# A change to a kernel

A Trainium2 kernel in raw Bass. Each change is traced through the code before it is run; then its result is given, and at the end why.

## The inputs

The reference program's inputs, by name, type and shape:

~~~text
L0_attn_hidden_states: float32 [4, 256, 512]
L0_attn_Wq: float32 [4096, 512]
L0_attn_Wk: float32 [1024, 512]
L0_attn_Wv: float32 [1024, 512]
L0_attn_Wo: float32 [512, 4096]
L0_attn_Wg: float32 [4096, 512]
L0_attn_Win: float32 [32, 512]
L0_attn_dt_bias: float32 [32]
L0_attn_A_log_bias: float32 [32]
L0_attn_gnorm_w: float32 [128]
L0_ffn_router_weight: float32 [64, 512]
L0_ffn_router_bias: float32 [64]
L0_ffn_expert_bias: float32 [64, 512]
L1_attn_in_proj_w: float32 [18560, 512]
L1_attn_conv_w: float32 [10240, 1, 4]
L1_attn_conv_b: float32 [10240]
L1_attn_dt_bias: float32 [128]
L1_attn_A_log: float32 [128]
L1_attn_D: float32 [128]
L1_attn_norm_w: float32 [8192]
L1_attn_out_proj_w: float32 [512, 8192]
L1_ffn_A: float32 [64, 16, 512]
L1_ffn_B: float32 [64, 512, 16]
L1_ffn_Wr: float32 [64, 512]
~~~

## The kernel

This version passes the check below. Parts that the changes do not touch are left out, as marked.

~~~python
from contextlib import ExitStack, contextmanager
import numpy as np
import concourse.bass as bass
from concourse import mybir
F32, F32R, BF16 = mybir.dt.float32, mybir.dt.float32r, mybir.dt.bfloat16
ALU = mybir.AluOpType
ACT = mybir.ActivationFunctionType
AX = mybir.AxisListType
ds = bass.ds
P = 128
NB, SEQ, HID = 4, 256, 512
TOK = NB * SEQ
NT = TOK // P
KC = HID // P
SLAB = 512
HALF = TOK // 2
EPS = 1e-5
HEAD = 32
H0, KV0, D0 = 32, 8, 128
REP0 = H0 // KV0
H1, P1, N1, G1 = 128, 64, 128, 8
INTER = H1 * P1
GH1 = H1 // G1
HH1 = GH1 // 2
NE = 64
# ... lines 26 to 43 left out
def joined(nc, K):
    with ExitStack() as K.mem:
        K.block = K.mem.enter_context(nc.Block())
        yield
class Core:
    pass
def build(nc, d, out):
    K = Core()
    with ExitStack() as ctx:
        K.sems = []
        def sem(name):
            s = ctx.enter_context(nc.semaphore(name))
            K.sems.append(s)
            return s
        def sb(name, shape, dt=F32):
            return ctx.enter_context(nc.sbuf_tensor(name, shape, dt))
        K.X = sb("X", [P, NT, HID])
        K.XTH = sb("XTH", [P, KC, TOK], F32R)
        K.XTL = sb("XTL", [P, KC, TOK], F32R)
        K.SH = [sb(f"slab_hi{i}", [P, KC, SLAB], F32R) for i in range(2)]
        K.SL = [sb(f"slab_lo{i}", [P, KC, SLAB], F32R) for i in range(2)]
        K.RAW = [sb(f"slab_raw{i}", [P, SLAB]) for i in range(KC)]
        K.ident = sb("ident", [P, P])
        K.st6 = sb("stats", [P, NT, 6])
        K.mv = sb("mean_var", [P, NT, 2])
        K.rstd = sb("rstd", [P, NT])
        K.mhalf = sb("minus_half", [P, NT])
        def bank(name):
            return ctx.enter_context(nc.psum_tensor(name, [P, SLAB], F32))
        K.PJ = [bank("proj0"), bank("proj1")]
        K.PT = bank("turned")
        K.PD = bank("decay")
        K.PY = bank("core_y")
        K.PO = bank("core_o")
        K.raw_loaded = [sem(f"raw_loaded{c}") for c in range(KC)]
        K.hi_done, K.lo_done = sem("hi_done"), sem("lo_done")
        K.unit_done = sem("unit_done")
        K.y_ready, K.turned = sem("y_ready"), sem("turned")
        K.ot_hi, K.ot_lo = sem("ot_hi"), sem("ot_lo")
        K.slab = K.unit = K.tile = 0
        S = {n: sem(n) for n in SEMS}
        K.S = S
# ... lines 86 to 106 stand in the diff
    + [f"{n}_{v}" for v in "01" for n in ("dt_ld", "dt_a", "dt_v", "dt_T", "dt_c", "dt_st")]
    + [f"{n}_{v}" for v in "01" for n in ("rt_ld", "rt_a", "rt_v", "rt_T", "rt_x", "rt_g")]
    + ["at_ld", "at_rows", "at_ra", "at_rope", "at_sum", "at_qh", "at_vT", "at_v", "at_vTT", "at_xc", "at_pair", "at_e", "at_m",
       "at_mask", "at_y", "at_th", "at_gate", "at_yg", "at_sq", "at_ss", "at_p", "at_x", "at_rl"]
    + ["bc_ld", "bc_w", "bc_a", "bc_tap", "bc_cm", "bc_st0", "bc_st1", "bc_st2", "bc_st3"]
    + ["mx_ld", "mx_bc", "mx_row0", "mx_row1", "mx_row2", "mx_row3", "mx_cut", "mx_a", "mx_tap", "mx_th", "mx_cm", "mx_hsT", "mx_pt", "mx_hs",
       "mx_pof", "mx_cb", "mx_bt", "mx_e", "mx_m", "mx_xc", "mx_hd", "mx_xd", "mx_y", "mx_yb",
       "mx_to", "mx_gth", "mx_gate", "mx_q", "mx_rs", "mx_acc0", "mx_acc1", "mx_x", "mx_p", "mx_sum", "mx_rl"]
    + ["ad_gate", "ad_st"]
)
def load_chunk(K, sp, n, c, src, width=SLAB):
    sp.wait_ge(K.lo_done, HEAD + KC * n + c - (KC - 1))
    sp.dma_start(K.RAW[c][:, 0:width], src).then_inc(K.raw_loaded[c], 16)
def split_hi(nc, K, act, n, par, c, last_unit, width=SLAB, scale=1.0):
# ... lines 121 to 127 left out
def split_lo(nc, K, dve, n, par, c, width=SLAB, scale=None):
# ... lines 129 to 135 left out
    op.then_inc(K.lo_done, 1)
def unit(nc, K, pe, par, parts, wait_slab=None, wait_tile=None):
    if wait_slab is not None:
        pe.wait_ge(K.lo_done, HEAD + KC * (wait_slab + 1))
    if wait_tile is not None:
        pe.wait_ge(K.ot_lo, HEAD + wait_tile + 1)
    to = K.PJ[par] if isinstance(par, int) else par
    for c in range(KC):
        ah, al, bh, bl = parts(c)
        nc.tensor.matmul(to[:, 0:bh.shape[-1]], al, bh, start=(c == 0), stop=False)
        nc.tensor.matmul(to[:, 0:bh.shape[-1]], ah, bl, start=False, stop=False)
        mm = nc.tensor.matmul(to[:, 0:bh.shape[-1]], ah, bh, start=False, stop=(c == KC - 1))
    mm.then_inc(K.unit_done, 1)
def channel_parts(K, slot, block, half):
    def parts(c):
        a, b = slice(block * P, block * P + P), slice(half * HALF, half * HALF + HALF)
        return K.SH[slot][:, c, a], K.SL[slot][:, c, a], K.XTH[:, c, b], K.XTL[:, c, b]
    return parts
# ... lines 154 to 162 left out
def turn_tile(nc, K, pe, m, src, free, count, bank=None):
# ... lines 164 to 169 left out
def tile_hi(nc, K, act, m, t, out_unit, bank=None):
# ... lines 171 to 174 left out
def tile_lo(nc, K, dve, m, t, bank=None):
# ... lines 176 to 180 left out
    S = K.S
# ... lines 182 to 217 left out
def norm_phase(nc, K, v, src, stats_made):
    S = K.S
    stats, aggr, rs, xn, xnT, xh, xl = (S[f"{n}_{v}"] for n in ("stats", "aggr", "rs", "xn", "xnT", "xh", "xl"))
    N, U = K.slab, K.unit
    mem = K.mem
# ... lines 223 to 225 left out
    block = K.block
# ... lines 227 to 314 left out
def decay_phase(nc, K, d, sums, dtk, turned):
    S = K.S
    ld, av, vv, tt, cc, st = (S[f"{n}_0"] for n in ("dt_ld", "dt_a", "dt_v", "dt_T", "dt_c", "dt_st"))
    N, U = K.slab, K.unit
    mem = K.mem
    def sb(name, shape, dt=F32):
        return mem.enter_context(nc.sbuf_tensor(f"{name}_0", shape, dt))
# ... lines 322 to 327 left out
    block = K.block
    @block.sync
    def _(sp):
# ... lines 331 to 334 left out
        for b in range(NB):
            sp.dma_start(sums[b].rearrange("c (h i) -> h c i", i=P),
                         G[b * H0:(b + 1) * H0, :].rearrange("h (c i) -> h c i", i=P)).then_inc(st, 16)
        sp.wait_ge(st, HEAD + 16 * NB)
    @block.tensor
    def _(pe):
        pe.wait_ge(S["xl_a"], HEAD + NT)
        for half in range(2):
            unit(nc, K, pe, half, channel_parts(K, N % 2, 0, half), wait_slab=N)
# ... lines 344 to 349 left out
    def _(act):
# ... lines 351 to 364 left out
        for k, (dst, bank, sign) in enumerate(((dtk, K.PT, 1.0), (turned[0], K.PD, 1.0), (turned[1], K.PO, -1.0))):
            act.wait_ge(tt, HEAD + k + 1)
            nc.scalar.activation(dst[:, :, :].rearrange("p (b i) h -> p i b h", i=2),
                                 bank[:, 0:2 * P].rearrange("p (i b h) -> p i b h", i=2, b=NB), ACT.Copy, scale=sign).then_inc(cc, 1)
# ... lines 369 to 401 left out
def attention_phase(nc, K, d, sums, dtk, upto, left):
    S = K.S
    N, U, T = K.slab, K.unit, K.tile
# ... lines 405 to 415 left out
    with ExitStack() as mem:
        def sb(name, shape, dt=F32):
            return mem.enter_context(nc.sbuf_tensor(f"at_{name}", shape, dt))
# ... lines 419 to 429 left out
        K.XTB = [PS[0], PS[1], PS[0], PS[1]]
# ... lines 431 to 434 left out
        GT = [sb(f"gate{i}", [P, SLAB]) for i in range(GRING)]
        SQ = [sb(f"sq{i}", [P, SLAB]) for i in range(2)]
        ss = [sb(f"ss{i}", [P, REP0]) for i in range(2)]
        rinv = [sb(f"rinv{i}", [P, REP0]) for i in range(2)]
        gnorm = sb("gnorm", [P, 1])
# ... lines 440 to 446 stand in the diff
            kind, i = units[s]
            return k[:, i * HALF:(i + 1) * HALF] if kind == "k" else q[:, i % 4, (i // 4) * HALF:(i // 4 + 1) * HALF]
        def load_slab(sp, n, kind, g, c):
            if kind == 0:
                load_chunk(K, sp, n, c, d["w_kv"][ds(g, 1), :, c, :].rearrange("g p n -> (g p) n"), 256)
            else:
                w = d[{1: "w_q", 2: "w_g", 3: "w_o"}[kind]]
                load_chunk(K, sp, n, c, w[ds(g, 1), :, c, :].rearrange("g p n -> (g p) n"))
        @block.sync
        def _(sp):
# ... lines 457 to 459 left out
            def round_(g, last):
# ... lines 461 to 466 left out
                for b in range(NB):
                    for it in range(2):
                        src = sums[b, it:it + 1, ds(REP0 * P * g, REP0 * P)].broadcast_to([P, REP0 * P])
                        sp.dma_start(GB[b][:, it, :, :].rearrange("p h n -> p (h n)"), src).then_inc(S["at_rows"], 16)
# ... lines 471 to 484 left out
        def _(pe):
# ... lines 486 to 494 left out
            def product(g, t):
# ... lines 496 to 508 left out
                mm.then_inc(S["at_y"], 1)
            def round_(g, last):
                n, m = N + 4 * g, T + NT * g
                for s, (kind, i) in enumerate(units):
                    if last:
                        for t in XT_AT.get(s, ()):
                            if t < 2:
                                pe.wait_ge(S["at_m"], HEAD + PAIRS * KV0)
# ... lines 517 to 544 left out
                    else:
                        pe.wait_ge(S["at_x"], HEAD + NT * g + pi + 1 - back)
                    slot, w = (N + slab_of[kind]) % 2, n + slab_of[kind]
                    if kind in "kv":
                        unit(nc, K, pe, s % 2, channel_parts(K, slot, int(kind == "v"), i), wait_slab=w)
                    elif kind == "q":
                        unit(nc, K, pe, s % 2, channel_parts(K, slot, i % 4, i // 4), wait_slab=w)
                    elif kind == "g":
                        unit(nc, K, pe, s % 2, token_parts(K, slot, i), wait_slab=w)
                    else:
                        unit(nc, K, pe, s % 2, output_parts(K, slot, i), wait_slab=w, wait_tile=m + i)
# ... lines 556 to 565 left out
        def _(act):
            act.wait_ge(S["at_ld"], HEAD + 48)
            def round_(g, last):
                n, u, m = N + 4 * g, U + SLOTS * g, T + NT * g
                for s, (kind, i) in enumerate(units):
# ... lines 571 to 582 left out
                    if r in YSLOT:
                        t = YSLOT.index(r)
                        act.wait_ge(S["at_y"], HEAD + NT * g + t + 1)
                        act.wait_ge(S["at_ss"], HEAD + NT * g + t - 1)
                        nc.scalar.activation(SQ[t % 2][:, :], K.PY[:, :], ACT.Square).then_inc(S["at_sq"], 1)
# ... lines 588 to 609 left out
                    if kind == "v":
                        act.wait_ge(K.unit_done, HEAD + u + s + 1)
                        act.wait_ge(S["at_vTT"], HEAD + 2 * g)
                        nc.scalar.activation(vT[:, i * HALF:(i + 1) * HALF], K.PJ[s % 2][:, :], ACT.Copy).then_inc(S["at_vT"], 1)
                    elif kind == "g":
                        act.wait_ge(K.unit_done, HEAD + u + s + 1)
                        act.wait_ge(K.turned, HEAD + m + before(i) + 1)
                        nc.scalar.activation(GT[i % GRING][:, :], K.PJ[s % 2][:, :], ACT.Tanh, scale=0.5).then_inc(S["at_th"], 1)
# ... lines 618 to 624 left out
        def _(dve):
            dve.wait_ge(S["at_ld"], HEAD + 48)
            def round_(g, last):
                n, u, m = N + 4 * g, U + SLOTS * g, T + NT * g
                for s, (kind, i) in enumerate(units):
# ... lines 630 to 671 left out
                    elif kind == "o":
                        dve.wait_ge(K.unit_done, HEAD + u + s + 1)
                        nc.vector.tensor_tensor(K.X[:, i, :], K.PJ[s % 2][:, :], K.X[:, i, :], ALU.add).then_inc(S["at_x"], 1)
                        if last:
                            dve.wait_ge(S["at_x"], HEAD + NT * g + i + 1)
                            stream_stats(nc, K, i, S["stats_b"])
                            tile_aggr(nc, K, dve, "b", i)
                    if last:
                        for t in XN_AT.get(s, ()):
                            if t == 0:
                                dve.wait_ge(S["at_rope"], HEAD + 10 * KV0)
# ... lines 683 to 688 left out
        def _(pool):
            def round_(g, last):
                m = T + NT * g
                for s, (kind, i) in enumerate(units):
# ... lines 693 to 715 left out
                    for t in range(NT):
                        if YSLOT[t] - 2 == r:
                            pool.wait_ge(S["at_v"], HEAD + 2 * g + t // 4 + 1)
                            pool.wait_ge(S["at_y"], HEAD + (NT * g + (t - 2 if t % 2 == 0 else t - 3)))
                            alone(pool)
                            nc.gpsimd.tensor_tensor(XC[t % 4][:, :, :], V[:, t:t + 1, :].broadcast_to([P, REP0, D0]),
                                                    bc(dtk[:, t, ds(REP0 * g, REP0)], [P, REP0, D0]), ALU.mult).then_inc(S["at_xc"], 1)
# ... lines 723 to 738 left out
def adapter_router(nc, K, d, block, mem, gates, room, XN, XTB, XT_PREV, room_read, room_reads):
    S = K.S
    av, vv, tt, xs = (S[f"{n}_1"] for n in ("rt_a", "rt_v", "rt_T", "rt_x"))
    N, U = K.slab, K.unit
    def sb(name, shape, dt=F32):
        return mem.enter_context(nc.sbuf_tensor(f"rt1_{name}", shape, dt))
# ... lines 745 to 753 left out
    def _(pe):
        for half in range(2):
            for t in (4 + 2 * half, 5 + 2 * half):
                tile_xt_turn(nc, K, pe, "d", t, XN[t % 4], XTB[t], XT_PREV[t])
            if half == 0:
                pe.wait_ge(S["mx_acc1"], HEAD + NT * G1 - 1)
                pe.wait_ge(S["xl_d"], HEAD + NT // 2)
            else:
                pe.wait_ge(S["mx_acc1"], HEAD + NT * G1)
                pe.wait_ge(S["xl_d"], HEAD + NT)
            unit(nc, K, pe, half, channel_parts(K, N % 2, 0, half), wait_slab=N)
# ... lines 765 to 770 left out
    def _(act):
        def scores(half):
            act.wait_ge(K.unit_done, HEAD + U + half + 1)
            nc.scalar.activation(scT[:, half * HALF:(half + 1) * HALF], K.PJ[half][:, :], ACT.Copy).then_inc(av, 1)
# ... lines 775 to 789 left out
    def _(dve):
# ... lines 791 to 825 left out
        step(nc.vector.tensor_tensor(gates, R1, bc(rs[:, :], [P, NT, NE]), ALU.mult))
    K.slab += 1
    K.unit += 2
def conv_start(nc, act, acc, bankp, cw3, cb, inc):
    nc.scalar.activation(acc[:, :], bankp[:, :], ACT.Identity, bias=cb, scale=cw3).then_inc(inc, 1)
def conv_taps(nc, dve, acc, bankp, taps, tap, count):
    a = acc[:, :].rearrange("p (b n) -> p b n", b=2)
    x = bankp[:, :].rearrange("p (b n) -> p b n", b=2)
    for k in range(1, 4):
        if k > 1:
# ... lines 836 to 841 stand in the diff
    DTS, BC = R + 1, R + 2
    u_dt = [U + 3, U + 8]
    mem = K.mem
    def u_bc(u):
        return U + 4 + u + (u >= 4)
    def sb(name, shape, dt=F32):
        return mem.enter_context(nc.sbuf_tensor(f"md_{name}", shape, dt))
    XNB, XNC = ([sb(f"xn{i}_{v}", [P, HID]) for i in range(4)] for v in "bc")
    ve = sb("var_eps", [P, NT])
    rbias, EB, scT = sb("router_bias", [P, 1]), sb("expert_bias", [P, HID]), sb("scores_T", [P, TOK])
    LG, E, R1, R2 = (sb(n, [P, NT, NE]) for n in ("scores", "exp", "rest", "rest2"))
# ... lines 853 to 859 left out
    acc = [sb(f"acc{i}", [P, HALF]) for i in range(4)]
    E0, E1 = (mem.enter_context(nc.psum_tensor(f"md_bank{i}", [P, SLAB], F32)) for i in range(2))
    block = K.block
    rld, rav, rvv, rtt, rxs, rgn = (S[f"{n}_0"] for n in ("rt_ld", "rt_a", "rt_v", "rt_T", "rt_x", "rt_g"))
    ld, av, vv, tt, cc, st = (S[f"{n}_1"] for n in ("dt_ld", "dt_a", "dt_v", "dt_T", "dt_c", "dt_st"))
    XTB = K.XTB[0:4] + [K.PY, K.PO, K.PD, K.PY]
    XTB_PREV = [0, 0, 0, 0, 4, 4, 4, 5]
    XTC = [E0, E1, K.PJ[0], K.PJ[1], K.PD, K.PT, K.PD, K.PT]
    XTC_PREV = [0, 0, 0, 0, 0, 0, 5, 6]
    SCB = [K.PT, E0]
    RTB = [E1, K.PJ[1]]
    MIX = [K.PY, K.PO, K.PD, K.PT]
    RING = [K.PJ[1], E0, E1, K.PY, K.PO, K.PJ[0]]
# ... lines 873 to 888 stand in the diff
        load(0)
        load(1)
        for u in range(32):
# ... lines 892 to 897 left out
            k = u // 8
            sp.dma_start(scratch[k * SLAB + (u % 4) * P:k * SLAB + (u % 4 + 1) * P, (u // 4 % 2) * HALF:(u // 4 % 2 + 1) * HALF],
                         acc[u % 4][:, :]).then_inc(S[f"bc_st{u % 4}"], 16)
# ... lines 901 to 906 stand in the diff
            tile_xt_turn(nc, K, pe, "b", t, XNB[t % 4], XTB[t], XTB_PREV[t])
        def turn_c(t):
            tile_xt_turn(nc, K, pe, "c", t, XNC[t % 4], XTC[t], XTC_PREV[t])
# ... lines 910 to 920 left out
        def mix(h):
            pe.wait_ge(rav, HEAD + (4, 12)[h])
            pe.wait_ge(rld, HEAD + 48)
            if h == 0:
                pe.wait_ge(S["xl_b"], HEAD + NT)
            for t in range(4 * h, 4 * h + 4):
                if h:
                    pe.wait_ge(rxs, HEAD + t - 3)
                rows = slice((t % 2) * NE, (t % 2 + 1) * NE)
                nc.tensor.matmul(MIX[t % 4][:, :], wT[rows, (t // 2) * P:(t // 2 + 1) * P], EB[rows, :],
                                 start=True, stop=True).then_inc(rtt, 1)
        def dt_unit(h):
# ... lines 933 to 935 left out
            unit(nc, K, pe, K.PJ[0], channel_parts(K, DTS % 2, 0, h), wait_slab=DTS)
        def turn(src, ready, bank, ats):
            pe.wait_ge(vv, HEAD + ready)
# ... lines 939 to 944 stand in the diff
        scores_turn(0)
        turn_b(6)
        turn_b(7)
        pe.wait_ge(S["xl_b"], HEAD + NT)
        unit(nc, K, pe, K.PJ[1], channel_parts(K, R % 2, 0, 1), wait_slab=R)
# ... lines 950 to 958 left out
        for u in range(32):
# ... lines 960 to 981 left out
            elif u >= 6:
                pe.wait_ge(S["bc_tap"], HEAD + 3 * (u - 5))
            unit(nc, K, pe, RING[u % 6], channel_parts(K, (BC + u // 8) % 2, u % 4, u // 4 % 2), wait_slab=BC + u // 8)
    @block.gpsimd
    def _(pool):
# ... lines 987 to 1017 left out
        def lows(n):
            for c in range(KC):
                pool.wait_ge(K.hi_done, HEAD + KC * n + c + 1)
                alone(pool)
                nc.gpsimd.tensor_tensor(K.SL[n % 2][:, c, :], K.RAW[c][:, :], K.SH[n % 2][:, c, :].bitcast(F32),
                                        ALU.subtract).then_inc(K.lo_done, 1)
# ... lines 1024 to 1044 left out
    def _(act):
# ... lines 1046 to 1049 left out
        def scores(h):
            act.wait_ge(K.unit_done, HEAD + U + h + 1)
            nc.scalar.activation(scT[:, h * HALF:(h + 1) * HALF], K.PJ[h][:, :], ACT.Identity, bias=rbias[:, :]).then_inc(rav, 1)
# ... lines 1053 to 1067 left out
        def z_half(h):
            act.wait_ge(K.unit_done, HEAD + u_dt[h])
            nc.scalar.activation(z[:, h * HALF:(h + 1) * HALF], K.PJ[0][:, :], ACT.Identity, bias=bias[:, :]).then_inc(av, 1)
# ... lines 1071 to 1074 left out
        act.wait_ge(rld, HEAD + 48)
# ... lines 1076 to 1095 left out
        for u in range(33):
# ... lines 1097 to 1106 left out
            if u < 32:
                act.wait_ge(K.unit_done, HEAD + u_bc(u))
                act.wait_ge(S[f"bc_st{u % 4}"], HEAD + 16 * (u // 4))
                blk = first_block + 4 * k + u % 4
                conv_start(nc, act, acc[u % 4], RING[u % 6], K.CW[:, blk:blk + 1, 3], K.CB[:, blk:blk + 1], S["bc_a"])
            if u > 0:
                act.wait_ge(S["bc_tap"], HEAD + 3 * u)
                nc.scalar.activation(acc[(u - 1) % 4][:, :], acc[(u - 1) % 4][:, :], ACT.Silu, scale=2.0).then_inc(S["bc_cm"], 1)
# ... lines 1115 to 1132 left out
            if u == R_AT:
                act.wait_ge(tt, HEAD + 5)
                nc.scalar.activation(to_end[:, :, :].rearrange("p b h -> p (b h)"), K.PT[:, :], ACT.Exp, scale=-1.0).then_inc(cc, 1)
                act.wait_ge(cc, HEAD + 4)
                nc.scalar.activation(from_start[:, :, :], upto[:, 1::2, :], ACT.Exp).then_inc(cc, 1)
    @block.vector
    def _(dve):
# ... lines 1140 to 1192 left out
        def taps(u):
            k = u // 8
            blk = first_block + 4 * k + u % 4
            dve.wait_ge(S["bc_a"], HEAD + u + 1)
            conv_taps(nc, dve, acc[u % 4], RING[u % 6], [K.CW[:, blk:blk + 1, i] for i in range(3)], S["bc_tap"], 3 * u)
# ... lines 1198 to 1220 left out
        nc.vector.tensor_scalar(K.CB[:, :], K.CB[:, :], 0.5, None, ALU.mult).then_inc(S["bc_w"], 1)
# ... lines 1222 to 1268 left out
def mixer_phase(nc, K, d, sums, scratch, dtk, upto, less, from_start, to_end, out):
    S = K.S
    N, U, T = K.slab, K.unit, K.tile
# ... lines 1272 to 1279 left out
    HW = HH1 * P1
    POOL_SILU = 6
    COLS = 4
    gain = 1.0 / (INTER // G1)
    XT_PREV = [0, 0, 0, 1, 2, 3, 4, 5]
    XN_AT = {OFF + 12: (0, 1), OFF + 13: (2, 3), OFF + 14: (4,), OFF + 15: (5,)}
    XT_AT = {OFF + 14: (0, 1), OFF + 15: (2, 3)}
# ... lines 1287 to 1299 stand in the diff
        CBM = sb("CBM", [P, NT, P])
        CBO = sb("CBO", [P, NB, P])
        acc = [sb(f"acc{i}", [P, HALF]) for i in range(3)]
        th = sb("th", [P, HALF])
        M = [sb(f"m{i}", [P, 4, P]) for i in range(4)]
        XCH = [sb(f"xch{i}", [P, HH1, P1]) for i in range(2)]
        XD = [sb(f"xd{i}", [P, HH1, P1]) for i in range(2)]
        TO = sb("to", [P, HW])
        HD = [sb(f"hd{i}", [P, HW]) for i in range(2)]
        acc.append(HD[1])
        TH = [th, TO]
# ... lines 1311 to 1323 stand in the diff
        def _(sp):
            def slab(q, j):
# ... lines 1326 to 1341 stand in the diff
                for s in range(2):
                    q = 2 * g + s
                    if s == 0:
                        sp.wait_ge(K.unit_done, HEAD + U + 2 * SLOTS * g)
                        sp.dma_start(BT[:, :], scratch[ds(g * P, P), :]).then_inc(S["mx_bc"], 16)
# ... lines 1347 to 1360 stand in the diff
            group(G1 - 1, True)
        @block.tensor
        def _(pe):
            def product(q, s, t):
# ... lines 1365 to 1368 left out
                if t == 0:
                    pe.wait_ge(S["mx_tap"], HEAD + 3 * NT * (q + 1))
                for h in range(HH1):
# ... lines 1372 to 1376 left out
                if t % 2:
                    pe.wait_ge(S["mx_xd"], HEAD + NB * q + b + 1)
                    pe.wait_ge(S["mx_to"], HEAD + NB * q + b)
                    nc.tensor.matmul(K.PO[:, :], CBO[:, b, :], XD[b % 2][:, :, :], start=True, stop=True).then_inc(S["mx_pof"], 1)
            def half(g, s, last):
                q = 2 * g + s
                n, m = N + 3 * q, T + NT * q
                for sl, (kind, i) in enumerate(units):
# ... lines 1385 to 1388 left out
                    if r in TURN:
                        t = TURN.index(r)
                        free, count = (K.ot_lo, m + t - 1) if t >= 2 else (S["mx_hs"], NT * q + 8)
                        if last and s == 1 and t == 7:
                            count = m + 7
# ... lines 1394 to 1399 stand in the diff
                        elif u >= 2:
                            pe.wait_ge(S["mx_hs"], HEAD + NT * q + u - 1)
                        for k in range(4):
                            tr = nc.tensor.transpose(TB[u % 2][:, k * P:(k + 1) * P], acc[u % 4][:, k * P:(k + 1) * P], K.ident[:, :])
                        tr.then_inc(S["mx_hsT"], 1)
                    if s == 0 and sl in (4, 6):
                        i4 = (sl - 4) // 2
                        pe.wait_ge(S["mx_bc"], HEAD + 32 * (g + 1))
                        if i4 == 0:
                            pe.wait_ge(S["mx_to"], HEAD + NB * q)
# ... lines 1410 to 1414 left out
                    if s == 0 and sl == 8:
                        pe.wait_ge(S["mx_cb"], HEAD + 2 * g + 2)
                        for b in range(NB):
                            mm = nc.tensor.matmul(K.PO[:, b * P:(b + 1) * P], BT[:, 2 * b * P:(2 * b + 1) * P],
                                                  CT[:, (2 * b + 1) * P:(2 * b + 2) * P], start=True, stop=True)
                        mm.then_inc(S["mx_a"], 1)
                    if r in YSLOT:
                        t = YSLOT.index(r)
# ... lines 1423 to 1428 stand in the diff
                    elif sl == 1:
                        pe.wait_ge(S["mx_m"], HEAD + 16 * q)
# ... lines 1431 to 1444 stand in the diff
                        unit(nc, K, pe, sl % 2, output_parts(K, slot, i), wait_slab=w, wait_tile=m + i)
            for g in range(G1):
                for s in range(2):
                    half(g, s, g == G1 - 1)
        def channel_scale(q, j, c):
# ... lines 1450 to 1455 stand in the diff
                n, u0, m = N + 3 * q, U + SLOTS * q, T + NT * q
                for sl, (kind, i) in enumerate(units):
                    r = sl - OFF
                    for j, c in split.get(sl, []):
                        w = channel_scale(q, j, c)
                        split_hi(nc, K, act, n + j, (N + s + j) % 2, c, u0 + ended[j], scale=1.0 if w is None else w,
                                 width=P if last and s == 1 and j == 3 else SLAB)
# ... lines 1463 to 1481 left out
                    if r in SCORE1:
# ... lines 1483 to 1485 left out
                        else:
                            act.wait_ge(S[f"mx_row{t % 4}"], HEAD + 32 * q + 32)
                        for k in range(2):
                            act.wait_ge(S["mx_m"], HEAD + 16 * q + 2 * t + k - 1)
                            if t == 0 and k == 1:
                                act.wait_ge(S["mx_tap"], HEAD + 3 * (NT * q + 5))
# ... lines 1492 to 1498 left out
                            if t >= 4:
                                rl.then_inc(S["mx_rl"], 1)
                                act.wait_ge(S["mx_rl"], HEAD + 8 * q + 2 * (t - 4) + k + 1)
                                ex = nc.scalar.activation(PD[k][:, :], PD[k][:, :], ACT.Exp, scale=-1.0)
                            ex.then_inc(S["mx_e"], 1)
# ... lines 1504 to 1506 left out
                    if kind == "x":
                        act.wait_ge(K.unit_done, HEAD + u0 + sl + 1)
                        act.wait_ge(S["mx_hsT"], HEAD + NT * q + max(sl - 3, 0))
                        if i == 3:
# ... lines 1511 to 1517 stand in the diff
                        nc.scalar.activation(GT[i % GRING][:, :], K.PJ[sl % 2][:, :], ACT.Tanh, scale=0.5).then_inc(S["mx_gth"], 1)
                    elif s == 0:
                        act.wait_ge(K.unit_done, HEAD + u0 + sl + 1)
                        act.wait_ge(S["mx_x"], HEAD + NT * g)
                        nc.scalar.activation(ACC[:, i, :], K.PJ[sl % 2][:, :], ACT.Copy).then_inc(S["mx_acc0"], 1)
                    if 1 <= sl < 9:
                        act.wait_ge(S["mx_tap"], HEAD + 3 * (NT * q + sl))
# ... lines 1525 to 1527 left out
                        if sl == 2:
                            act.wait_ge(S["mx_sum"], HEAD + NB * q)
                        nc.scalar.activation(TH[(sl - 1) % 2][:, :], acc[(sl - 1) % 4][:, :], ACT.Tanh).then_inc(S["mx_th"], 1)
            for g in range(G1):
                for s in range(2):
                    half(g, s, g == G1 - 1)
# ... lines 1534 to 1539 stand in the diff
                for sl, (kind, i) in enumerate(units):
                    r = sl - OFF
                    for j, c in split.get(sl, []):
                        split_lo(nc, K, dve, n + j, (N + s + j) % 2, c, scale=channel_scale(q, j, c),
                                 width=P if last and s == 1 and j == 3 else SLAB)
# ... lines 1545 to 1547 left out
                    if s == 0 and sl in (4, 6):
                        i4 = (sl - 4) // 2
                        dve.wait_ge(S["mx_a"], HEAD + 3 * g + i4 + 1)
                        nc.vector.tensor_tensor(CBM[:, 4 * i4:4 * i4 + 4, :], K.PO[:, :].rearrange("p (t n) -> p t n", t=4),
                                                tri[:, :].unsqueeze(1).broadcast_to([P, 4, P]), ALU.mult).then_inc(S["mx_cb"], 1)
                    if r in YSLOT:
# ... lines 1554 to 1557 left out
                        nc.vector.tensor_tensor(HD[t % 2][:, :], K.PY[:, :], HD[t % 2][:, :], ALU.add).then_inc(S["mx_yb"], 1)
                        if t % 2:
                            dve.wait_ge(S["mx_pof"], HEAD + NB * q + b + 1)
# ... lines 1561 to 1563 left out
                            nc.vector.tensor_tensor(TO[:, :].rearrange("p (h n) -> p h n", h=HH1), K.PO[:, :].rearrange("p (h n) -> p h n", h=HH1),
                                                    bc(from_start[:, b, ds(HH1 * q, HH1)], [P, HH1, P1]), ALU.mult).then_inc(S["mx_to"], 1)
                    if r in SCORE1:
                        t = SCORE1.index(r)
                        for k in range(2):
                            dve.wait_ge(S["mx_e"], HEAD + 16 * q + 2 * t + k + 1)
                            dve.wait_ge(S["mx_y"], HEAD + NT * q + t - 1)
                            nc.vector.tensor_tensor(M[(2 * t + k) % 4][:, :, :], PD[k][:, :].rearrange("p (h n) -> p h n", h=4),
                                                    CBM[:, t:t + 1, :].broadcast_to([P, 4, P]), ALU.mult).then_inc(S["mx_m"], 1)
# ... lines 1573 to 1579 stand in the diff
                        a = acc[(sl - 1) % 4][:, :]
                        nc.vector.scalar_tensor_tensor(a, TH[(sl - 1) % 2][:, :], 1.0, a, ALU.add, ALU.mult).then_inc(S["mx_cm"], 1)
                    if last and s == 1:
                        for t in XT_AT.get(sl, ()):
                            tile_xt_lo(nc, K, dve, "d", t, XTB[t])
                    if kind == "g":
                        dve.wait_ge(S["mx_gth"], HEAD + NT * q + i + 1)
                        nc.vector.scalar_tensor_tensor(GT[i % GRING][:, :], GT[i % GRING][:, :], 1.0, K.PJ[sl % 2][:, :],
                                                       ALU.add, ALU.mult).then_inc(S["mx_gate"], 1)
                    elif kind == "o" and s == 1:
                        dve.wait_ge(K.unit_done, HEAD + u0 + sl + 1)
                        dve.wait_ge(S["mx_acc0"], HEAD + NT * g + i + 1)
                        nc.vector.tensor_tensor(ACC[:, i, :], K.PJ[sl % 2][:, :], ACC[:, i, :], ALU.add).then_inc(S["mx_acc1"], 1)
# ... lines 1593 to 1600 left out
                    if last and s == 1:
                        for t in XN_AT.get(sl, ()):
                            if t == 0:
                                dve.wait_ge(S["mx_bt"], HEAD + G1)
# ... lines 1605 to 1609 left out
        def _(pool):
            pool.wait_ge(S["mx_ld"], HEAD + 48)
            def half(g, s, last):
# ... lines 1613 to 1615 left out
                for sl in range(SLOTS):
                    r = sl - OFF
                    if sl == 0:
                        for t in range(4):
                            pool.wait_ge(S[f"mx_row{t}"], HEAD + 32 * q + 16)
# ... lines 1621 to 1623 left out
                    if 1 <= sl < 1 + POOL_SILU:
                        pool.wait_ge(S["mx_th"], HEAD + NT * q + sl)
                        alone(pool)
                        a = acc[(sl - 1) % 4][:, :]
# ... lines 1628 to 1632 left out
                    if last and s == 1 and sl == OFF + 12:
                        tiles_rstd(nc, K, pool, "d", 0, ve)
                    if r in SCORE1:
# ... lines 1636 to 1641 stand in the diff
                    if r in YSLOT:
                        t = YSLOT.index(r)
                        b = t // 2
                        pool.wait_ge(S["mx_yb"], HEAD + NT * q + t + 1)
                        if t % 2:
                            pool.wait_ge(S["mx_to"], HEAD + NB * q + b + 1)
                            alone(pool)
                            nc.gpsimd.tensor_tensor(HD[t % 2][:, :], HD[t % 2][:, :], TO[:, :], ALU.add).then_inc(S["mx_sum"], 1)
                            pool.wait_ge(S["mx_sum"], HEAD + NB * q + b + 1)
# ... lines 1651 to 1665 left out
                    if r in SCORE1:
# ... lines 1667 to 1669 left out
                        if t % 2 == 0:
                            pool.wait_ge(S["mx_xc"], HEAD + NT * q + t + 1)
                            pool.wait_ge(S["mx_pof"], HEAD + NB * q + b - 1)
# ... lines 1673 to 1697 left out
def adapter_phase(nc, K, d, gates, out, block, GT, first_banks):
    S = K.S
    N, U, T = K.slab, K.unit, K.tile
# ... lines 1701 to 1717 left out
    def _(pe):
        for h in range(2):
            n, m = N + 2 * h, T + NT * h
            order = ORDER_AD[h]
            for s, (kind, i) in enumerate(order):
# ... lines 1723 to 1725 left out
                if h == 0 and s == 0:
                    pe.wait_ge(S["mx_yb"], HEAD + 2 * NT * G1)
# ... lines 1728 to 1736 left out
                if kind == "g":
                    unit(nc, K, pe, bank(h, s), token_parts(K, N % 2, i), wait_slab=n)
                else:
                    unit(nc, K, pe, bank(h, s), output_parts(K, (N + 1) % 2, i), wait_slab=n + 1, wait_tile=m + i)
# ... lines 1741 to 1757 left out
    def _(dve):
        dve.wait_ge(S["mx_q"], HEAD + 2 * NT * G1)
# ... lines 1760 to 1786 left out
def layout(a):
# ... lines 1788 to 1794 left out
    return {
# ... lines 1796 to 1802 left out
        "w_dt0": np.tile(narrow(a["L0_attn_Win"]), (1, 1, P // H0)), "dt_bias0": np.tile(a["L0_attn_dt_bias"], P // H0).reshape(-1, 1),
# ... lines 1804 to 1817 left out
    sb = B.transpose(0, 2, 1).reshape(2, KC, P, HID).transpose(0, 2, 1, 3)
# ... lines 1819 to 1829 left out
~~~

## The check

Each version is built for the chip and then run in the instruction-level simulator with its race detector on. The run must end, and the outputs must be finite and agree with the reference within bounds. A version can fail by a data race, a semaphore race, a deadlock, NaN or inf, wrong values, a read of memory that it has not written, or a refusal by the build. The simulator fills memory that was never written with NaN and refuses most reads of bytes that still belong to an earlier tile.

## Change 1, to the kernel above

~~~diff
--- before.py
+++ after.py
@@ -86,21 +86,25 @@
         setup_phase(nc, K, d)
         sums = [nc.dram_tensor(f"sums{i}", s, F32, kind="Internal").ap() for i, s in enumerate(((NB, 2, H0 * P), (NT, P * P)))]
         bc_scratch = nc.dram_tensor("bc_scratch", (2 * G1 * N1, TOK), F32, kind="Internal").ap()
-        with ExitStack() as mem:
-            dt0, upto0, left0 = (mem.enter_context(nc.sbuf_tensor(n, [P, NT, H0], F32)) for n in ("dt0", "upto_sum0", "to_last0"))
-            with joined(nc, K):
-                norm_phase(nc, K, "a", d["w_dt0"], False)
-                decay_phase(nc, K, d, sums[0], dt0, [upto0, left0])
-            attention_phase(nc, K, d, sums[0], dt0, upto0, left0)
-        with ExitStack() as mem:
-            dt1, upto1, less1 = (mem.enter_context(nc.sbuf_tensor(n, [P, NT, P], F32)) for n in ("dt1", "upto_sum1", "less_sum1"))
-            from_start = mem.enter_context(nc.sbuf_tensor("from_start", [P, NB, P], F32))
-            to_end = mem.enter_context(nc.sbuf_tensor("to_end", [P, NB, P], F32))
-            K.CW = mem.enter_context(nc.sbuf_tensor("conv_w", [P, (INTER + 2 * G1 * N1) // P, 4], F32))
-            K.CB = mem.enter_context(nc.sbuf_tensor("conv_b", [P, (INTER + 2 * G1 * N1) // P], F32))
-            with joined(nc, K):
-                middle_phase(nc, K, d, sums[1], dt1, upto1, less1, from_start, to_end, bc_scratch)
-            mixer_phase(nc, K, d, sums[1], bc_scratch, dt1, upto1, less1, from_start, to_end, out)
+        with nc.Block() as K.block:
+            with ExitStack() as mem:
+                dt0, upto0, left0 = (mem.enter_context(nc.sbuf_tensor(n, [P, NT, H0], F32)) for n in ("dt0", "upto_sum0", "to_last0"))
+                with ExitStack() as K.mem:
+                    norm_phase(nc, K, "a", d["w_dt0"], False)
+                    decay_phase(nc, K, d, sums[0], dt0, [upto0, left0])
+                attention_phase(nc, K, d, sums[0], dt0, upto0, left0)
+            with ExitStack() as mem:
+                dt1, upto1, less1 = (mem.enter_context(nc.sbuf_tensor(n, [P, NT, P], F32)) for n in ("dt1", "upto_sum1", "less_sum1"))
+                from_start = mem.enter_context(nc.sbuf_tensor("from_start", [P, NB, P], F32))
+                to_end = mem.enter_context(nc.sbuf_tensor("to_end", [P, NB, P], F32))
+                K.CW = mem.enter_context(nc.sbuf_tensor("conv_w", [P, (INTER + 2 * G1 * N1) // P, 4], F32))
+                K.CB = mem.enter_context(nc.sbuf_tensor("conv_b", [P, (INTER + 2 * G1 * N1) // P], F32))
+                K.GB = [mem.enter_context(nc.sbuf_tensor(f"mx_g_all{i}", [P, HH1, P], F32)) for i in range(4)]
+                K.tri = mem.enter_context(nc.sbuf_tensor("mx_tri", [P, P], F32))
+                K.DB, K.NW = (mem.enter_context(nc.sbuf_tensor(f"mx_{n}", [P, w], F32)) for n, w in (("DB", H1), ("NW", INTER // P)))
+                with ExitStack() as K.mem:
+                    middle_phase(nc, K, d, sums[1], dt1, upto1, less1, from_start, to_end, bc_scratch)
+                mixer_phase(nc, K, d, sums[1], bc_scratch, dt1, upto1, less1, from_start, to_end, out)
 SEMS = (
     ["loaded", "loaded2"]
     + [f"{n}_{v}" for v in "abcd" for n in ("stats", "aggr", "rs", "xn", "xnT", "xh", "xl")]
@@ -440,7 +444,7 @@
         K.OTH = [sb(f"oth{i}", [P, KC, P], F32R) for i in range(2)]
         K.OTL = [sb(f"otl{i}", [P, KC, P], F32R) for i in range(2)]
         GB = [sb(f"g_all{b}", [P, 2, REP0, P]) for b in range(NB)]
-        block = mem.enter_context(nc.Block())
+        block = K.block
         def rotation(s):
             return s if s < 2 else s - 2
         def rotated(s, k, q):
@@ -836,6 +840,10 @@
             dve.wait_ge(tap, HEAD + count + k - 1)
         nc.vector.scalar_tensor_tensor(a[:, :, k:], x[:, :, 0:SEQ - k], taps[3 - k], a[:, :, k:],
                                        ALU.mult, ALU.add).then_inc(tap, 1)
+def row_load(K, sp, sums, q, t):
+    sp.wait_ge(K.S["mx_e"], HEAD + 16 * q + 2 * t - 6)
+    sp.dma_start(K.GB[t % 4][:, :, :].rearrange("p h n -> p (h n)"), sums[t:t + 1, ds(HH1 * P * q, HH1 * P)]
+                 .broadcast_to([P, HH1 * P])).then_inc(K.S[f"mx_row{t % 4}"], 16)
 def middle_phase(nc, K, d, sums, dtk, upto, less, from_start, to_end, scratch):
     S = K.S
     R, U = K.slab, K.unit
@@ -873,16 +881,19 @@
     STEPS = 9
     DT_READY, G_READY, R_READY = 8, 10, 11
     first_block = INTER // P
-    SCAN_AT, Q_AT, G_AT, R_AT, STORE_AT = 14, 18, 22, 26, 15
+    SCAN_AT, Q_AT, G_AT, R_AT, STORE_AT = 14, 18, 24, 28, 15
+    ROWS_AT = 24
     @block.sync
     def _(sp):
+        sp.wait_ge(S["at_y"], HEAD + NT * KV0)
         sp.dma_start(rbias[:, :], d["router_bias"]).then_inc(rld, 16)
-        for i in range(2):
-            sp.dma_start(EB[i * NE:(i + 1) * NE, :], d["expert_bias"]).then_inc(rld, 16)
         sp.dma_start(bias[:, :], d["dt_bias1"]).then_inc(ld, 16)
         sp.dma_start(alog[:, :], d["a_log1"]).then_inc(ld, 16)
         sp.dma_start(K.CW[:, :, :], d["conv_w"]).then_inc(S["bc_ld"], 16)
         sp.dma_start(K.CB[:, :], d["conv_b"]).then_inc(S["bc_ld"], 16)
+        sp.wait_ge(S["xnT_b"], HEAD + 4)
+        for i in range(2):
+            sp.dma_start(EB[i * NE:(i + 1) * NE, :], d["expert_bias"]).then_inc(rld, 16)
         def load(k):
             for c in range(KC):
                 load_chunk(K, sp, BC + k, c, d["w_bc"][k, :, c, :])
@@ -901,6 +912,13 @@
             if u == STORE_AT:
                 sp.wait_ge(vv, HEAD + G_READY)
                 sp.dma_start(sums.rearrange("t (h i) -> h t i", i=P), G[:, :].rearrange("h (t i) -> h t i", i=P)).then_inc(st, 16)
+            if u == ROWS_AT:
+                sp.dma_start(K.tri[:, :], d["tri"]).then_inc(S["mx_ld"], 16)
+                sp.dma_start(K.DB[:, :], d["D"]).then_inc(S["mx_ld"], 16)
+                sp.dma_start(K.NW[:, :], d["norm_w"]).then_inc(S["mx_ld"], 16)
+                sp.wait_ge(st, HEAD + 16)
+                for t in range(4):
+                    row_load(K, sp, sums, 0, t)
     @block.tensor
     def _(pe):
         def turn_b(t):
@@ -939,6 +957,8 @@
             for i, at in enumerate(ats):
                 tr = nc.tensor.transpose(bank[:, i * P:(i + 1) * P], src[:, at * P:(at + 1) * P], K.ident[:, :])
             tr.then_inc(tt, 1)
+        pe.wait_ge(S["at_x"], HEAD + NT * KV0 - 1)
+        pe.wait_ge(S["xl_b"], HEAD + 4)
         unit(nc, K, pe, K.PJ[0], channel_parts(K, R % 2, 0, 0), wait_slab=R)
         turn_b(4)
         turn_b(5)
@@ -1287,13 +1307,16 @@
     with ExitStack() as mem:
         def sb(name, shape, dt=F32):
             return mem.enter_context(nc.sbuf_tensor(f"mx_{name}", shape, dt))
+        PX = mem.enter_context(nc.psum_tensor("mx_normed", [P, SLAB], F32))
         PD = [K.PD, mem.enter_context(nc.psum_tensor("mx_decay1", [P, SLAB], F32))]
-        PX = mem.enter_context(nc.psum_tensor("mx_normed", [P, SLAB], F32))
         TB = [K.PT, PX]
         def turned_in(last, s, t):
             return K.PT if last and s == 1 and t == 7 else TB[t % 2]
         XTB = [PX, PD[0], PD[1], PX, PD[0], PD[1], PX, PD[0]]
-        XB = [K.PJ[0], PD[1], K.PJ[1], K.PY, PD[1], K.PJ[0], K.PJ[1], K.PY]
+        XB_FIRST = [PD[1], K.PJ[0], K.PJ[1], K.PY, PD[1], K.PJ[0], K.PJ[1], K.PY]
+        XB_LATER = [K.PJ[0], PD[1], K.PJ[1], K.PY, PD[1], K.PJ[0], K.PJ[1], K.PY]
+        def xb(q, i):
+            return (XB_LATER if q else XB_FIRST)[i]
         HS = sb("HS", [P, NT, HW])
         ACC = sb("ACC", [P, NT, HID])
         BT, CT = sb("BT", [P, TOK]), sb("CT", [P, TOK])
@@ -1311,13 +1334,11 @@
         GT = [sb(f"gate{i}", [P, SLAB]) for i in range(GRING)]
         K.OTH = [sb(f"oth{i}", [P, KC, P], F32R) for i in range(2)]
         K.OTL = [sb(f"otl{i}", [P, KC, P], F32R) for i in range(2)]
-        GB = [sb(f"g_all{i}", [P, HH1, P]) for i in range(4)]
-        tri = sb("tri", [P, P])
-        DB, NW = sb("DB", [P, H1]), sb("NW", [P, INTER // P])
+        GB, tri, DB, NW = K.GB, K.tri, K.DB, K.NW
         SSQ, ms, R1 = sb("ssq", [P, 2, NT]), sb("ms", [P, NT]), sb("r1", [P, NT])
         ve = sb("var_eps", [P, NT])
         XN = [x[:, i * SLAB:(i + 1) * SLAB] for x in (BT, CT) for i in range(2)]
-        block = mem.enter_context(nc.Block())
+        block = K.block
         def whole(ap):
             return ap.rearrange("g p n -> (g p) n")
         @block.sync
@@ -1326,16 +1347,6 @@
                 w = d[("w_x", "w_gate", "w_out")[j % 3]]
                 for c in range(KC):
                     load_chunk(K, sp, N + 3 * q + j, c, whole(w[ds(q + j // 3, 1), :, c, :]))
-            def row_load(q, t):
-                sp.wait_ge(S["mx_e"], HEAD + 16 * q + 2 * t - 6)
-                sp.dma_start(GB[t % 4][:, :, :].rearrange("p h n -> p (h n)"), sums[t:t + 1, ds(HH1 * P * q, HH1 * P)]
-                             .broadcast_to([P, HH1 * P])).then_inc(S[f"mx_row{t % 4}"], 16)
-            sp.dma_start(tri[:, :], d["tri"]).then_inc(S["mx_ld"], 16)
-            sp.dma_start(DB[:, :], d["D"]).then_inc(S["mx_ld"], 16)
-            sp.dma_start(NW[:, :], d["norm_w"]).then_inc(S["mx_ld"], 16)
-            sp.wait_ge(S["dt_st_1"], HEAD + 16)
-            for t in range(4):
-                row_load(0, t)
             for k in range(4):
                 sp.wait_ge(S[f"bc_st{k}"], HEAD + 16 * 8)
             def group(g, last):
@@ -1347,14 +1358,14 @@
                         sp.dma_start(CT[:, :], scratch[ds(g * P + G1 * N1, P), :]).then_inc(S["mx_bc"], 16)
                     slab(q, 2)
                     for t in range(4, NT):
-                        row_load(q, t)
+                        row_load(K, sp, sums, q, t)
                     if last and s == 1:
                         for c in range(KC):
                             load_chunk(K, sp, N + 3 * q + 3, c, d["w_r1"][:, c, :], P)
                     else:
                         slab(q, 3)
                         for t in range(4):
-                            row_load(q + 1, t)
+                            row_load(K, sp, sums, q + 1, t)
                         slab(q, 4)
             with sp.Fori(0, G1 - 1) as g:
                 group(g, False)
@@ -1394,6 +1405,8 @@
                         turn_tile(nc, K, pe, m + t, GT[t % GRING], free, count, turned_in(last, s, t))
                     if 4 <= sl < 12:
                         u = sl - 4
+                        if q == 0 and u == 0:
+                            pe.wait_ge(S["dt_c_1"], HEAD + 6)
                         pe.wait_ge(S["mx_cm"], HEAD + NT * q + u + 1)
                         if u == 0:
                             pe.wait_ge(K.ot_lo, HEAD + m)
@@ -1423,6 +1436,8 @@
                         if s == 0 and t == 0:
                             pe.wait_ge(S["mx_bt"], HEAD + g + 1)
                         product(q, s, t)
+                    if q == 0 and sl < 4:
+                        pe.wait_ge(S["bc_tap"], HEAD + 3 * (27, 30, 31, 32)[sl])
                     pk, pi = units[sl - 2]
                     if sl in (0, 2):
                         pe.wait_ge(S["mx_acc1" if s == 0 else "mx_acc0"], HEAD + (NT * g + (7 if sl == 0 else 8) - (NT if s == 0 else 0)))
@@ -1431,14 +1446,14 @@
                     elif sl == 3:
                         pe.wait_ge(S["mx_yb"], HEAD + NT * q)
                     elif sl < 10:
-                        pe.wait_ge(S["mx_tap"], HEAD + 3 * (NT * q + (1, 0, 2, 3, 5, 6)[sl - 4] + 1))
+                        pe.wait_ge(S["mx_tap"], HEAD + 3 * (NT * q + (int(q > 0), int(q == 0), 2, 3, 5, 6)[sl - 4] + 1))
                     elif pk == "g":
                         pe.wait_ge(S["mx_gate"], HEAD + NT * q + pi + 1)
                     else:
                         pe.wait_ge(S["mx_acc0" if s == 0 else "mx_acc1"], HEAD + NT * g + pi + 1)
                     slot, w = (N + s + slab_of[kind]) % 2, n + slab_of[kind]
                     if kind == "x":
-                        unit(nc, K, pe, XB[i], channel_parts(K, slot, i % 4, i // 4), wait_slab=w)
+                        unit(nc, K, pe, xb(q, i), channel_parts(K, slot, i % 4, i // 4), wait_slab=w)
                     elif kind == "g":
                         unit(nc, K, pe, sl % 2, token_parts(K, slot, i), wait_slab=w)
                     else:
@@ -1450,6 +1465,7 @@
             return NW[:, ds(4 * q + c, 1)] if j == 2 else None
         @block.scalar
         def _(act):
+            act.wait_ge(S["dt_st_1"], HEAD + 16)
             act.wait_ge(S["mx_ld"], HEAD + 48)
             def half(g, s, last):
                 q = 2 * g + s
@@ -1511,7 +1527,7 @@
                             act.wait_ge(K.y_ready, HEAD + m)
                         blk = 4 * q + i % 4
                         alone(act)
-                        conv_start(nc, act, acc[sl % 4], XB[i], K.CW[:, ds(blk, 1), 3], K.CB[:, ds(blk, 1)], S["mx_p"])
+                        conv_start(nc, act, acc[sl % 4], xb(q, i), K.CW[:, ds(blk, 1), 3], K.CB[:, ds(blk, 1)], S["mx_p"])
                     elif kind == "g":
                         act.wait_ge(K.unit_done, HEAD + u0 + sl + 1)
                         act.wait_ge(K.turned, HEAD + m + before(i) + 1)
@@ -1534,6 +1550,7 @@
         @block.vector
         def _(dve):
             dve.wait_ge(S["mx_ld"], HEAD + 48)
+            dve.wait_ge(K.lo_done, HEAD + KC * (N + 1))
             def half(g, s, last):
                 q = 2 * g + s
                 n, u0, m = N + 3 * q, U + SLOTS * q, T + NT * q
@@ -1573,7 +1590,7 @@
                     if kind == "x":
                         dve.wait_ge(S["mx_p"], HEAD + NT * q + i + 1)
                         blk = 4 * q + i % 4
-                        conv_taps(nc, dve, acc[sl % 4], XB[i], [K.CW[:, ds(blk, 1), k] for k in range(3)], S["mx_tap"], 3 * (NT * q + i))
+                        conv_taps(nc, dve, acc[sl % 4], xb(q, i), [K.CW[:, ds(blk, 1), k] for k in range(3)], S["mx_tap"], 3 * (NT * q + i))
                     if 1 + POOL_SILU <= sl < 9:
                         dve.wait_ge(S["mx_th"], HEAD + NT * q + sl)
                         dve.wait_ge(S["mx_cm"], HEAD + NT * q + sl - 1)
@@ -1636,6 +1653,9 @@
                         t = SCORE1.index(r)
                         pool.wait_ge(S["mx_hs"], HEAD + NT * q + 4 * (t // 4 + 1))
                         pool.wait_ge(S["mx_y"], HEAD + NT * q + t - 1)
+                        if q == 0 and t == 0:
+                            for k in range(4):
+                                pool.wait_ge(S[f"bc_st{k}"], HEAD + 16 * 8)
                         alone(pool)
                         nc.gpsimd.tensor_tensor(XCH[t % 2][:, :, :], HS[:, t, :].rearrange("p (h n) -> p h n", h=HH1),
                                                 bc(dtk[:, t, heads], [P, HH1, P1]), ALU.mult).then_inc(S["mx_xc"], 1)
~~~

### Trace

**Step 1, the hunks in order.**
1. `build`: four blocks become one `K.block`. `K.GB` (4 tiles), `K.tri`, `K.DB` and `K.NW` are allocated outside the middle phase.
2. Attention: `block = K.block`.
3. New `row_load`, writing `K.GB`, incrementing `mx_row*`.
4. Middle constants: `G_AT` 22→24, `R_AT` 26→28, `ROWS_AT = 24`. Sync gains waits on `at_y` and `xnT_b`; the `EB` loads move later.
5. Sync at u == 24: `tri`, `DB`, `NW` and four row loads.
6. Middle PE: waits on `at_x` and `xl_b`.
7. Mixer: `PX` is allocated before `PD[1]`; `XB` splits into `XB_FIRST` and `XB_LATER`.
8. Mixer: local `GB`, `tri`, `DB`, `NW` and the private block go.
9. Mixer sync: the early loads are removed; `row_load` calls are rewritten.
10. Mixer PE: waits `dt_c_1` 6, `bc_tap` 81/90/93/96, new tap counts, `xb`.
11. Act: `dt_st_1` wait, `xb`. Vector: `lo_done` wait, `xb`. Pool: `bc_st*` waits.

**Step 2, space.** One `GB` tile is 8·128·4 = 4096 B, four are 16384 B. `tri` is 512, `DB` 512, `NW` 64·4 = 256. The middle phase grows by 17664 B. Its fixed tensors: X, XTH, XTL, SH and SL at 16 KiB each, RAW 8 KiB, about 89 KiB. The dt1 group adds about 18 KiB and the new tiles 17.25 KiB, about 124 KiB. Printed middle tensors (XNB, XNC 16 KiB, scores about 14 KiB, acc 8 KiB) bring it near 162 KiB. Lines 853 to 859 are left out, so the total cannot be completed. The mixer holds the same tensors as before.

**Step 3, PSUM names.** Six banks live in K. The middle adds `E0`, `E1`; the mixer reuses the pair in order, so `PX` takes the place of `E0` and `PD[1]` that of `E1`. Ring: u=26 → index 2 `E1`, 27 → `PY`, 28 → `PO`, 29 → `PJ[0]`, 30 → `PJ[1]`, 31 → `E0`.

**Step 4, first mixer units, q = 0.** Can a unit overwrite a bank whose taps still run?
- sl 0 writes `PD[1]` = `E1`: wait 3·27 covers u=26.
- sl 1 writes `PJ[0]`: 3·30 covers u=29.
- sl 2 writes `PJ[1]`: 3·31 covers u=30.
- sl 3 writes `PY`: 3·32 covers u=27 and everything else, `E0` included.
- The transpose into `PX` comes at sl 5 and the product into `PO` at sl 4, both behind 3·32.
The tap count follows the conv_start read, because the taps of u wait `bc_a` at u + 1. These four banks are protected.

**Step 5, slots 4 to 9.** For q = 0, sl 4 writes `PD[1]`, last used by i=0: int(q>0)=0, wait 3·1. sl 5 writes `PJ[0]`, last used by i=1: wait 3·2. For q > 0 the first two swap: sl 4 `PD[1]` was i=1, wait 3·(8q+2); sl 5 `PJ[0]` was i=0, wait 3·(8q+1). sl 6 `PJ[1]` waits i=2, sl 7 `PY` waits i=3, sl 8 `PJ[0]` waits i=5, sl 9 `PJ[1]` waits i=6. All six match the last user. Act and Vector take the bank from the same `xb(q, i)`, so no reader looks at another bank. At q = 15 the later table applies again, unchanged from before.

**Step 6, bank `K.PT`.** The first mixer transpose goes to `TB[0] = K.PT` at sl 4. Its last middle reader is the `to_end` Exp, incrementing `cc`. Is 6 reachable? `from_start` waits `cc` 4 straight after `to_end` issues. dtk holds 1024 columns, two banks; upto likewise. Two plus two copies make 4, `to_end` and `from_start` make 6, consistent with `tt` 5 before `to_end`. The copy lines are left out, but nothing printed contradicts 6.

**Step 7, attention to middle.** Could the first middle unit write `PJ[0]` under the last residual add? The last output units alternate banks, so tile 6 sits in `PJ[0]` and tile 7 in `PJ[1]`. `at_x` ≥ HEAD+63 means tile 6 is added. The `PJ[1]` unit waits `xl_b` HEAD+NT, whose tile 7 needs X after its add. `PS[0]`, `PS[1]` carry `XTB` 0 to 3, and `PS[1]` shares memory with `E0`; `xl_b` 4 releases them. `PY` was read before the gated tile turned, and PE already waited `ot_lo` for the last output units.

**Step 8, moved loads.** `row_load(K, sp, sums, 0, t)` waits `mx_e` ≥ 32−6+2t, at most 32, met by the HEAD value. It reads `sums`, stored at u = 15; `sp.wait_ge(st, HEAD + 16)` stands before it. A load after its completion count sees landed data, as the Trainium skill's DMA page requires. `mx_ld` still gets 48, `mx_row0..3` 16 each. At u = 24 attention's bytes below these tiles are long dead. The counts in `group` are unchanged.

**Step 9, sync at the middle start.** `rbias`, `bias`, `alog`, `CW`, `CB` land after `at_y` reaches 64, the last attention product. `EB` waits for `xnT_b` 4, when the attention-side normalised tiles have been turned. Neither wait depends on a later sync DMA in the printed lines: `at_y` comes from PE after slabs already issued. No cycle shows. Which attention tensors lie underneath is in lines left out.

**Step 10, reused SBUF in the mixer.** Act waits `dt_st_1` before its first `acc` write, so the DMA read of `G` is over. By then Act itself has passed `tt` 5, hence PE has read the turned sources. Pool writes `XCH` only after all four `bc_st` reach 8·16, so the middle `acc` stores are complete. `BT` and `CT` loads stand behind the same four waits on sync. `HS` overlays `XNB`/`XNC`, whose turns precede the last of the 32 bc units. Does `th` or `M` reach the middle `acc`? The exact offset depends on lines 853 to 859, so this cannot be decided from printed lines.

**Step 11, semaphore order.** `lo_done` is incremented by Pool in `lows` and by Vector in `split_lo`. The new Vector wait for `KC * (N + 1)` puts Vector's mixer increments after Pool's for slab N. Pool's middle increments follow `hi_done`; Pool's code opening that phase is left out. `hi_done` and `unit_done` each show one incrementing engine.

**Step 12, decay to attention.** The barrier vanishes with no new wait. Sync waits `st` 64 first, and Act and Vector wait `at_ld` 48, loaded after that. PE's decay transposes wait on vectors computed from both `PJ` banks, so attention's first units follow the Act reads of them; the Trainium skill's TensorE page states matmuls finish in program order. Act reads `PT`, `PD`, `PO` before its later work in a strict FIFO, and value transposes wait on Act's `at_vT`. Dependence on decay buffers in the left-out lines stays unresolved.

**Step 13, weighing.** Every printed bank handover has a matching count. The riskiest new access is the write of `PD[1]` at mixer slot 0, closed by `bc_tap` 3·27. The remaining risk is a race on reused SBUF or on `lo_done` where lines are missing. The forecast is a pass.

Verdict before the run: it passes the check (chance of passing: 66 in 100).

### Result

The version passed the check. It also gave the right result on a Trainium2 chip.

## Why change 1 passed

A near version failed with a semaphore race:

~~~text
SemaphoreRace: DVE (I-30111) increments semaphore 105:lo_done from 192 to 193 and is not ordered after PE (I-13077)'s wait for it >= 192, which can be met by Pool (I-11947) (incremented it to 190), Pool (I-11950) (incremented it to 191), Pool (I-11953) (incremented it to 192) and also by Pool (I-11947) (incremented it to 190), Pool (I-11950) (incremented it to 191) and this update: on hardware the wait may pass after either.
~~~

From that version to this one:

~~~diff
--- before.py
+++ after.py
@@ -1551,4 +1551,5 @@
         def _(dve):
             dve.wait_ge(S["mx_ld"], HEAD + 48)
+            dve.wait_ge(K.lo_done, HEAD + KC * (N + 1))
             def half(g, s, last):
                 q = 2 * g + s
~~~

The change removes the block boundary before the mixer, so the hand-over of `lo_done` from Pool to DVE is no longer ordered by it. With `HEAD` 32, slabs count 1 + 32 + 2 + 4, so the mixer starts at N = 39. Its first PE unit waits for `HEAD + KC * (wait_slab + 1)` = 32 + 4·40 = 192.

In the near version DVE waited only for `mx_ld` before its mixer loop. Its first `split_lo` increment was then ordered neither after PE's wait nor after all of Pool's increments that the wait counts. The message says PE's wait for 192 can be met by Pool's 190, 191 and 192, or by Pool's 190, 191 and DVE's update, so PE might pass with Pool's last piece of slab 39 unfinished.

This version adds `dve.wait_ge(K.lo_done, HEAD + KC * (N + 1))`, again 192. DVE cannot increment until all of Pool's increments up to 192 have arrived, so its update can no longer stand in for one. The deciding rule is that an increment which a wait does not count, but which could stand in for one that it counts, must be ordered after that wait or after the increments that it counts. In the kernel before, the middle phase and the mixer were in separate blocks; that boundary stood between the middle phase and DVE's mixer increments. Reused banks have their own printed waits, such as `bc_tap` at 3·27 before `PD[1]`.

The trace in hindsight. The forecast was right. Step 11 decided it: it quoted `KC * (N + 1)` and placed Vector's mixer increments after Pool's for slab N. It gave no value; the count is 192, the number in the message. Step 2's total, step 6's count of 6, step 7's sharing of `PS[1]` with `E0`, step 10's overlays of the middle `acc` and step 12's value-transpose and decay-buffer claims rested on left-out lines. The passing run settles for the simulator the doubts about `lo_done`, reused SBUF and space, and the chip run gave the right result.

To carry over. When a block boundary is removed and a counting semaphore passes from one incrementing engine to another, check that the new engine's first increment is ordered after the old engine's last count, or after every wait that it could otherwise help to meet.
